# A change to a kernel

A Trainium2 kernel in Tile for eight cores. Each change is traced through the code before it is run; then its result is given, and at the end why.

## The inputs

From the reference program:

~~~python
kernel_name = 'mk_conv_seq_d1_conv_nchw512_aa349c'
_drawn_inputs = setup_float32
def setup_float32(seed: int = 0):
    np.random.seed(seed)
    _w = jnp.asarray
    def _rec_inputs():
        import jax
        import jax.numpy as jnp
        _gk = jax.random.key(0)
        x = -0.000125 + 0.9999 * jax.random.normal(jax.random.fold_in(_gk, 1), (4, 512, 128, 128), jnp.float32)
        return x
    x = _rec_inputs()
    def _L0_conv_setup():
        import jax, jax.numpy as jnp
        import numpy as np
        DIM = 512
        NB = 8
        BS = DIM // NB
        MODES = (64, 33)
        LAM = 0.01
        B, H, W = (4, 128, 128)
        def _complex_linear(zr, zi, wr, wi, br, bi):
            yr = jnp.einsum('bhwni,nij->bhwnj', zr, wr) - jnp.einsum('bhwni,nij->bhwnj', zi, wi) + br
            yi = jnp.einsum('bhwni,nij->bhwnj', zr, wi) + jnp.einsum('bhwni,nij->bhwnj', zi, wr) + bi
            return (yr, yi)
        def _softshrink(y, lam):
            return jnp.sign(y) * jnp.maximum(jnp.abs(y) - lam, 0.0)
        key = jax.random.key(0)
        ks = jax.random.split(key, 10)
        f32 = jnp.float32
        return {'x': jax.random.normal(ks[0], (B, DIM, H, W), dtype=f32), 'w1_real': jax.random.normal(ks[1], (NB, BS, BS), dtype=f32) * 0.02, 'w1_imag': jax.random.normal(ks[2], (NB, BS, BS), dtype=f32) * 0.02, 'b1_real': jax.random.normal(ks[3], (NB, BS), dtype=f32) * 0.02, 'b1_imag': jax.random.normal(ks[4], (NB, BS), dtype=f32) * 0.02, 'w2_real': jax.random.normal(ks[5], (NB, BS, BS), dtype=f32) * 0.02, 'w2_imag': jax.random.normal(ks[6], (NB, BS, BS), dtype=f32) * 0.02, 'b2_real': jax.random.normal(ks[7], (NB, BS), dtype=f32) * 0.02, 'b2_imag': jax.random.normal(ks[8], (NB, BS), dtype=f32) * 0.02, 'fuse_w': jax.random.normal(ks[9], (DIM, DIM), dtype=f32) * 0.02}
    _L0_conv_all = _L0_conv_setup()
    _L0_conv_in = {k: v for k, v in _L0_conv_all.items() if k in ('w1_real', 'w1_imag', 'b1_real', 'b1_imag', 'w2_real', 'w2_imag', 'b2_real', 'b2_imag', 'fuse_w', )}
    del _L0_conv_all
    return {
        "x": x,
        "L0_conv_w1_real": _L0_conv_in["w1_real"],
        "L0_conv_w1_imag": _L0_conv_in["w1_imag"],
        "L0_conv_b1_real": _L0_conv_in["b1_real"],
        "L0_conv_b1_imag": _L0_conv_in["b1_imag"],
        "L0_conv_w2_real": _L0_conv_in["w2_real"],
        "L0_conv_w2_imag": _L0_conv_in["w2_imag"],
        "L0_conv_b2_real": _L0_conv_in["b2_real"],
        "L0_conv_b2_imag": _L0_conv_in["b2_imag"],
        "L0_conv_fuse_w": _L0_conv_in["fuse_w"],
    }
def setup_float32(seed=0):
    import zlib
    import numpy as np
    out = dict(_drawn_inputs(seed))
    spreads = {}
    factors = {'L0_conv_w1_real': 8.0,
     'L0_conv_w1_imag': 8.0,
     'L0_conv_b1_real': 8.0,
     'L0_conv_b1_imag': 8.0,
     'L0_conv_w2_real': 8.0,
     'L0_conv_w2_imag': 8.0,
     'L0_conv_b2_real': 8.0,
     'L0_conv_b2_imag': 8.0}
    for name, (base, spread) in spreads.items():
        noise = np.random.default_rng([zlib.crc32(name.encode()), seed]).standard_normal(out[name].shape)
        drawn = base * np.exp(spread * noise) if base else spread * noise
        out[name] = jnp.asarray(drawn.astype(out[name].dtype))
    for name, factor in factors.items():
        out[name] = (out[name] * factor).astype(out[name].dtype)
    return out
def setup_inputs():
    return {k: jnp.asarray(v).astype(jnp.bfloat16) for k, v in setup_float32(0).items()}
~~~

## The kernel

This version passes the check below.

~~~python
from contextlib import ExitStack
import numpy as np
import ml_dtypes
from concourse import bass, mybir
from concourse.libnrt import PhysicalAddress, get_dma_mask_from_physical, logical_to_physical_core_id
ET = mybir.EngineType
ACT = mybir.ActivationFunctionType
ALU = mybir.AluOpType
BF = mybir.dt.bfloat16
F32 = mybir.dt.float32
GROUP = [list(range(8))]
LAM = 0.01
KW, KH = 33, 64
KWP = 5
def input_shard_spec():
    blk = (("core_a", "core_b", "hbm"), None, None)
    bias = (("core_a", "core_b", "hbm"), None)
    return {
        "L0_conv_w1_real": blk, "L0_conv_w1_imag": blk, "L0_conv_w2_real": blk, "L0_conv_w2_imag": blk,
        "L0_conv_b1_real": bias, "L0_conv_b1_imag": bias, "L0_conv_b2_real": bias, "L0_conv_b2_imag": bias,
    }
def _tables():
    n = np.arange(128)
    s = 1.0 / np.sqrt(128.0)
    th = 2 * np.pi * np.outer(n, np.arange(KH)) / 128
    tw = 2 * np.pi * np.outer(n, np.arange(KW)) / 128
    fh = np.concatenate([np.cos(th), -np.sin(th)], 1) * s
    fh2 = np.concatenate([np.concatenate([fh[p::2], fh[p::2]], 0) for p in (0, 1)], 1)
    fw = np.concatenate([np.cos(tw), np.sin(tw)], 1) * s
    ident = np.eye(128)
    c, i = np.cos(th).T * s, np.sin(th).T * s
    gri = np.concatenate([np.concatenate([c, -i], 0), np.concatenate([i, c], 0)], 1)
    gir = np.concatenate([np.concatenate([-i, c], 0), np.concatenate([c, i], 0)], 1)
    iw = np.zeros((128, 128))
    for kw in range(KW):
        a = (1.0 if kw == 0 else 2.0) * s
        iw[10 + 2 * kw] = a * np.cos(tw[:, kw])
        iw[11 + 2 * kw] = -a * np.sin(tw[:, kw])
    return np.concatenate([fh2, fw, ident, gri, gir, iw], 1).astype(ml_dtypes.bfloat16)
def _phys(arm, rank):
    return logical_to_physical_core_id(arm.logical - arm.logical % 8 + rank, arm.node_id_4)
def kernel(tc, ins, outs):
    nc = tc.nc
    out = outs[0]
    x = ins["x"]
    tab_d = nc.inline_tensor(_tables(), name="tab")
    pid = nc.partition_id()
    with ExitStack() as es:
        pool = lambda name, bufs, **k: es.enter_context(tc.tile_pool(name=name, bufs=bufs, **k))
        const = pool("const", 1)
        p_t1 = pool("t1", 1)
        p_ck = pool("ck", 2)
        p_ex = pool("ex", 1)
        p_mine = pool("mine", 4)
        ps_a = pool("psa", 4, space=bass.MemoryType.PSUM)
        ps_o = pool("pso", 2, space=bass.MemoryType.PSUM)
        ps_f = pool("psf", 1, space=bass.MemoryType.PSUM)
        tab = const.tile([128, tab_d.shape[1]], BF, name="tabs")
        fh, cw, sw, ident = tab[:, 0:256], tab[:, 256:289], tab[:, 289:322], tab[:, 322:450]
        gri, gir, iw = tab[:, 450:706], tab[:, 706:962], tab[0:80, 962:1090]
        xa = const.tile([128, 32, 2, 128], BF, name="xa")
        xs_t = [const.tile([128, 4, 2048], BF, name=f"xs{i}") for i in range(2)]
        stage = const.tile([128, 2048], BF, name="stage")
        NS = 3
        slots_t = [const.tile([128, 7, 1024], BF, name=f"slots{i}") for i in range(NS)]
        dr_t = [const.tile([128, 8, KWP * KH], BF, name=f"dr{i}") for i in range(2)]
        gd_t = [const.tile([80, 16, 512], BF, name=f"gd{i}") for i in range(2)]
        def load_xa(b, n=1):
            w = 32 // n
            for g in range(n):
                for half in range(2):
                    nc.sync.dma_start(
                        out=xa[64 * half:64 * half + 64, w * g:w * g + w, :, :].rearrange("p c r w -> p c (r w)"),
                        in_=x[b, bass.ds(pid * 64 + 32 * half + w * g, w), :, :].rearrange("c (p r) w -> p c (r w)", r=2))
        def load_xs(b):
            for ct in range(0, 4, 2):
                nc.sync.dma_start(
                    out=xs_t[b % 2][:, ct:ct + 2, :],
                    in_=x[b, 128 * ct:128 * ct + 256, bass.ds(pid * 16, 16), :].rearrange("(t c) h w -> c t (h w)", t=2))
        def piece(kind, b, p, skip0):
            buf = xa if kind == "xa" else xs_t[b % 2]
            if kind == "xa":
                nc.vector.memset(buf[:, 8 * p:8 * p + 8, 0, 0:1], 0.0)
            else:
                nc.vector.memset(buf[:, p, 0:1], 0.0)
            def go(rank):
                if kind == "xa":
                    for half in range(2):
                        c0 = rank * 64 + 32 * half + 8 * p
                        nc.sync.dma_start(
                            out=buf[64 * half:64 * half + 64, 8 * p:8 * p + 8, :, :].rearrange("p c r w -> p c (r w)"),
                            in_=x[b, bass.ds(c0, 8), :, :].rearrange("c (p r) w -> p c (r w)", r=2))
                else:
                    nc.sync.dma_start(
                        out=buf[:, p, :], in_=x[b, 128 * p:128 * p + 128, bass.ds(rank * 16, 16), :].rearrange("c h w -> c (h w)"))
            if skip0:
                for arm in tc.SwitchCoreId([ET.SP], n=128):
                    if arm.logical % 8:
                        go(arm.logical % 8)
            else:
                go(pid)
        feeds = []
        def feed_credit(kind, b):
            f = len(feeds)
            feeds.append((kind, b))
            buf = xa if kind == "xa" else xs_t[b % 2]
            first = 4 if kind == "xa" else 1
            for arm in tc.SwitchCoreId([ET.Pool], n=128):
                if arm.logical % 8 == 0:
                    masks = [get_dma_mask_from_physical(int(arm) % 128, _phys(arm, k)) for k in range(first, first + 4)]
                    total = sum(bin(m).count("1") for m in masks)
                    for i, m in enumerate(masks):
                        pa = PhysicalAddress.from_phys(_phys(arm, first + i), node_id=arm.node_id_4)
                        cc.remote_sem_update(s_fcredit[f], pid=pa.pnc, routing_id=pa.rid, release=[buf[:]] if i == 0 else [],
                                             dma_engine_mask=m, local_sem=l_fcredit)
                    cc.wait_inc(l_fcredit, total, block_collective=True)
        def feed():
            f = len(feeds) - 1
            kind, b = feeds[f]
            buf = xa if kind == "xa" else xs_t[b % 2]
            first = 4 if kind == "xa" else 1
            for arm in tc.SwitchCoreId([ET.Pool, ET.SP], n=128):
                rank = arm.logical % 8
                here, root = int(arm) % 128, _phys(arm, 0)
                q = rank - first
                if rank == 0:
                    total = sum(bin(get_dma_mask_from_physical(_phys(arm, k), here)).count("1") for k in range(first, first + 4))
                    cc.wait_inc(s_feed[f], total, acquire=[buf[:]])
                    continue
                mine = 0 <= q < 4
                if mine:
                    if kind == "xa":
                        for half in range(2):
                            c0 = 32 * half + 8 * q
                            nc.sync.dma_start(
                                out=stage[64 * half:64 * half + 64, :].rearrange("p (c f) -> p c f", c=8),
                                in_=x[b, c0:c0 + 8, :, :].rearrange("c (p r) w -> p c (r w)", r=2))
                    else:
                        nc.sync.dma_start(out=stage[:], in_=x[b, 128 * q:128 * q + 128, 0:16, :].rearrange("c h w -> c (h w)"))
                if mine:
                    mask = get_dma_mask_from_physical(here, root)
                    back = get_dma_mask_from_physical(root, here)
                    cc.wait_inc(s_fcredit[f], bin(back).count("1"), block_collective=True)
                    pa = PhysicalAddress.from_phys(root, node_id=arm.node_id_4)
                    src = stage[:].rearrange("p (c r w) -> p c r w", c=8, r=2) if kind == "xa" else stage[:]
                    dst = buf[:, 8 * q:8 * q + 8, :, :] if kind == "xa" else buf[:, q, :]
                    cc.remote_dma(dst, src, remote_sem=s_feed[f], pid=pa.pnc, routing_id=pa.rid, dma_engine_mask=mask, local_sem=l_feed[f])
        def feed_settle():
            f = len(feeds) - 1
            first = 4 if feeds[f][0] == "xa" else 1
            for arm in tc.SwitchCoreId([ET.Pool], n=128):
                if 0 <= arm.logical % 8 - first < 4:
                    mask = get_dma_mask_from_physical(int(arm) % 128, _phys(arm, 0))
                    cc.wait_inc(l_feed[f], bin(mask).count("1"), acquire_for_writing=[stage[:]], block_collective=True)
        flip = [0]
        def evict(o, i):
            flip[0] ^= 1
            if flip[0]:
                nc.scalar.copy(out=o, in_=i)
            else:
                nc.vector.tensor_copy(o, i)
        es.enter_context(tc.manual_schedule(engines={ET.PE, ET.Activation, ET.DVE, ET.SP, ET.Pool}))
        cc = es.enter_context(tc.collective(
            replica_groups=GROUP, shared_outs=[t[:] for t in slots_t + dr_t + gd_t + xs_t + [xa]], sems=8 * NS + 25))
        left = list(cc.sems)
        take = lambda n: [left.pop(0) for _ in range(n)]
        s_data = [take(7) for _ in range(NS)]
        s_credit, s_x1, s_x2 = take(NS), take(4), take(4)
        l_data, l_x, s_feed, s_fcredit = take(4), take(2), take(3), take(3)
        l_credit, l_fcredit = take(1)[0], take(1)[0]
        l_feed = take(3)
        BL = nc.gpsimd.remote_dma_broadcast_local_sem_inc
        open_x, open_g = [], []
        def settle_g():
            while open_g:
                src = open_g.pop()
                for arm in tc.SwitchCoreId([ET.Pool], n=128):
                    if arm.logical % 8:
                        cc.wait_inc(l_x[1], BL, acquire_for_writing=[src[:]], block_collective=True)
        def settle_x():
            while open_x:
                sem, src = open_x.pop()
                cc.wait_inc(sem, BL, acquire_for_writing=[src], block_collective=True)
        warm = const.tile([128, 1], F32, name="warm")
        nc.vector.memset(warm[:], 0.0)
        nc.scalar.activation(warm[:], warm[:], ACT.Gelu)
        nc.sync.dma_start(out=tab[:], in_=tab_d[:, :])
        fwt = [p_mine.tile([128, 2, 512], BF, name="mine") for _ in range(2)]
        for t in range(2):
            nc.sync.dma_start(out=fwt[t][:], in_=ins["L0_conv_fuse_w"][256 * t:256 * t + 256, :].rearrange("(t p) c -> p t c", p=128))
        load_xa(0, 4)
        w1 = const.tile([128, 128], BF, name="w1")
        w2 = const.tile([128, 128], BF, name="w2")
        bb = const.tile([128, 2], BF, name="bb")
        for w, r, i in ((w1, "L0_conv_w1_real", "L0_conv_w1_imag"), (w2, "L0_conv_w2_real", "L0_conv_w2_imag")):
            nc.gpsimd.dma_start(out=w[0:64, 0:64], in_=ins[r][0, :, :])
            nc.gpsimd.dma_start(out=w[64:128, 64:128], in_=ins[r][0, :, :])
            nc.gpsimd.dma_start(out=w[0:64, 64:128], in_=ins[i][0, :, :])
            nc.gpsimd.dma_start(out=w[64:128, 0:64], in_=ins[i][0, :, :])
        for col, r, i in ((0, "L0_conv_b1_real", "L0_conv_b1_imag"), (1, "L0_conv_b2_real", "L0_conv_b2_imag")):
            nc.gpsimd.dma_start(out=bb[0:64, col:col + 1], in_=ins[r][0, :].unsqueeze(1))
            nc.gpsimd.dma_start(out=bb[64:128, col:col + 1], in_=ins[i][0, :].unsqueeze(1))
        dd = const.tile([128, 8 * KWP, KH], BF, name="dd")
        nc.gpsimd.memset(dd[:], 0.0)
        for g in gd_t:
            nc.gpsimd.memset(g[0:10, :, :], 0.0)
        b1 = const.tile([128, 1], F32, name="b1")
        b2p = const.tile([128, 1], F32, name="b2p")
        b2m = const.tile([128, 1], F32, name="b2m")
        wt = const.tile([128, 4, 512], BF, name="wt")
        wn = const.tile([128, 2, 4, 512], BF, name="wn")
        def prep_small():
            for w in (w1, w2):
                nc.vector.tensor_scalar(out=w[64:128, 0:64], in0=w[64:128, 0:64], scalar1=-1.0, scalar2=None, op0=ALU.mult)
            nc.vector.tensor_copy(b1[:], bb[:, 0:1])
            nc.vector.tensor_scalar(out=b2p[:], in0=bb[:, 1:2], scalar1=-LAM, scalar2=None, op0=ALU.add)
            nc.vector.tensor_scalar(out=b2m[:], in0=bb[:, 1:2], scalar1=LAM, scalar2=None, op0=ALU.add)
        def prep_fuse(ct):
            sl = slice(128 * ct, 128 * ct + 128)
            ps = ps_a.tile([128, 512], F32, name="ps")
            for ot in range(4):
                o = slice(128 * ot, 128 * ot + 128)
                nc.tensor.matmul(ps[:, o], lhsT=fwt[ot // 2][:, ot % 2, sl], rhs=ident, start=True, stop=True)
            nc.scalar.copy(out=wn[:, 0, ct, :], in_=ps[:])
            nc.vector.tensor_copy(wt[:, ct, :], ps[:])
            nc.vector.tensor_tensor(out=wt[:, ct, sl], in0=ps[:, sl], in1=ident, op=ALU.add)
        def prep_swap():
            nc.sync.dma_start(out=wn[64:128, 1, :, :], in_=wn[0:64, 0, :, :])
            nc.sync.dma_start(out=wn[0:64, 1, :, :], in_=wn[64:128, 0, :, :])
        def s1(b):
            t1 = p_t1.tile([128, KH, 3, 64], BF, name="t1")
            def neg(q):
                nc.vector.tensor_scalar(out=t1[:, :, 2, 8 * q:8 * q + 8], in0=t1[:, :, 0, 8 * q:8 * q + 8], scalar1=-1.0, scalar2=None, op0=ALU.mult)
                nc.vector.tensor_scalar(out=t1[:, :, 2, 32 + 8 * q:40 + 8 * q], in0=t1[:, :, 0, 32 + 8 * q:40 + 8 * q], scalar1=-1.0, scalar2=None, op0=ALU.mult)
            def step(g):
                pa = [ps_a.tile([128, 4, 2, KH], F32, name="ps") for _ in range(2)]
                for j in range(4):
                    for r in range(2):
                        for half in range(2):
                            p = slice(64 * half, 64 * half + 64)
                            nc.tensor.matmul(pa[half][:, j, :, :], lhsT=xa[p, 4 * g + j, r, :], rhs=fh[p, 128 * r:128 * r + 128], start=r == 0, stop=r == 1)
                for half in range(2):
                    c = slice(32 * half + 4 * g, 32 * half + 4 * g + 4)
                    evict(t1[:, :, 0:2, c].rearrange("w k r c -> w r k c"), pa[half][:].rearrange("w c r k -> w r k c"))
                if g % 2:
                    neg(g // 2)
            return t1, [lambda g=g: step(g) for g in range(8)]
        def s2_mlp(b, t1):
            zs, hs = {}, {}
            def s2(g):
                ps = ps_a.tile([128, 8, KW], F32, name="ps")
                z = p_ck.tile([128, 8, KW], BF, name="z", bufs=4)
                for j in range(8):
                    kh = 8 * g + j
                    nc.tensor.matmul(ps[:, j, :], lhsT=t1[:, kh, 0:2, :], rhs=cw, start=True, stop=False)
                    nc.tensor.matmul(ps[:, j, :], lhsT=t1[:, kh, 1:3, :], rhs=sw, start=False, stop=True)
                nc.scalar.copy(out=z[:], in_=ps[:])
                zs[g] = z
            def l1(g):
                ps = ps_a.tile([128, 8, KW], F32, name="ps")
                h = p_ck.tile([128, 8, KW], BF, name="h", bufs=2)
                nc.tensor.matmul(ps[:], lhsT=w1[:], rhs=zs[g][:], start=True, stop=True)
                nc.scalar.activation(h[:], ps[:], ACT.Gelu, bias=b1[:], scale=1.0)
                hs[g] = h
            def l2(g):
                h = hs.pop(g)
                ps = ps_a.tile([128, 8, KW], F32, name="ps")
                r1 = p_ck.tile([128, 8, KW], BF, name="r1", bufs=2)
                r2 = p_ck.tile([128, 8, KW], BF, name="r2", bufs=3)
                nc.tensor.matmul(ps[:], lhsT=w2[:], rhs=h[:], start=True, stop=True)
                nc.scalar.activation(r1[:], ps[:], ACT.Relu, bias=b2p[:], scale=1.0)
                nc.vector.tensor_scalar(out=r2[:], in0=ps[:], scalar1=b2m[:], scalar2=0.0, op0=ALU.add, op1=ALU.min)
                hs["r", g] = r1, r2
            def diff(g):
                r1, r2 = hs["r", g]
                nc.vector.tensor_tensor(out=r2[:], in0=r2[:], in1=zs.pop(g)[:], op=ALU.subtract)
            def total(g):
                r1, r2 = hs.pop(("r", g))
                nc.vector.tensor_tensor(out=dd[:, KWP:KWP + KW, 8 * g:8 * g + 8].rearrange("c w h -> c h w"), in0=r1[:], in1=r2[:], op=ALU.add)
            def step(i):
                if i < 8:
                    s2(i)
                if 0 <= i - 1 < 8:
                    l1(i - 1)
                if 0 <= i - 2 < 8:
                    l2(i - 2)
                if 0 <= i - 3 < 8:
                    total(i - 3)
                if 0 <= i - 2 < 8:
                    diff(i - 2)
                if i == 9:
                    total(7)
            return [lambda i=i: step(i) for i in range(10)]
        def exchange1(b):
            dr = dr_t[b % 2]
            settle_x()
            inc = cc.remote_dma_broadcast_einops(
                dr[:], dd[:].rearrange("p (s k) h -> p s (k h)", s=8), remote_sem=s_x1[b], rearrange="R p S f -> S p R f", local_sem=l_x[0])
            open_x.append((l_x[0], dd[:]))
            cc.wait_inc(s_x1[b], inc, acquire=[dr[:]])
        def fuse(b):
            st = {}
            def fstep(k):
                dr = dr_t[b % 2]
                if k == 0:
                    st["gs"] = p_ex.tile([128, KWP * 2, 512], BF, name="gs")
                two = k + 1 < KWP
                px, py = [ps_a.tile([128, 512], F32, name="ps") if k == 2 else ps_f.tile([128, 512], F32, name=n) for n in ("px", "py")]
                lo, hi = slice(0, 64), slice(64, 128)
                for R in range(8):
                    s0, s1_ = slice(k * KH, k * KH + KH), slice((k + 1) * KH, (k + 2) * KH)
                    f = dict(start=R == 0, stop=R == 7)
                    nc.tensor.matmul(px[lo, :], lhsT=dr[lo, R, s0], rhs=wn[lo, R % 2, R // 2, :], **f)
                    nc.tensor.matmul(py[hi, :], lhsT=dr[hi, R, s0], rhs=wn[hi, 1 - R % 2, R // 2, :], **f)
                    if two:
                        nc.tensor.matmul(px[hi, :], lhsT=dr[lo, R, s1_], rhs=wn[lo, R % 2, R // 2, :], **f)
                        nc.tensor.matmul(py[lo, :], lhsT=dr[hi, R, s1_], rhs=wn[hi, 1 - R % 2, R // 2, :], **f)
                f0 = p_ck.tile([128, 512], BF, name="f0")
                nc.scalar.copy(out=f0[lo, :], in_=px[lo, :])
                nc.vector.tensor_copy(f0[hi, :], py[hi, :])
                st[k] = (f0, gri)
                if two:
                    f1 = p_ck.tile([128, 512], BF, name="f1")
                    nc.scalar.copy(out=f1[lo, :], in_=py[lo, :])
                    nc.vector.tensor_copy(f1[hi, :], px[hi, :])
                    st[k + 1] = (f1, gir)
            def gstep(k):
                f, tb = st[k]
                for ri in range(2):
                    ps = ps_a.tile([128, 512], F32, name="ps")
                    nc.tensor.matmul(ps[:], lhsT=tb[:, 128 * ri:128 * ri + 128], rhs=f[:], start=True, stop=True)
                    evict(st["gs"][:, 2 * k + ri, :], ps[:])
            def send():
                gd = gd_t[b % 2]
                settle_x()
                for arm in tc.SwitchCoreId([ET.Pool], n=128):
                    if arm.logical % 8:
                        cc.remote_dma_broadcast_einops(
                            gd[:], st["gs"][:], remote_sem=s_x2[b], rearrange="R (S a) j o -> S (R j) a o", local_sem=l_x[1])
                open_g.append(st["gs"])
                cc.wait_inc(s_x2[b], 14, acquire=[gd[:]])
            F = lambda k: (lambda: fstep(k))
            G = lambda *ks: (lambda: [gstep(k) for k in ks])
            return [F(0), F(2), G(0, 1), F(4), G(2, 3), G(4), send]
        def emit(b):
            st = {}
            def dense(i):
                ot, ch = i // 4, i % 4
                o = slice(128 * ot, 128 * ot + 128)
                ps = ps_o.tile([128, 512], F32, name="po")
                for ct in range(4):
                    nc.tensor.matmul(ps[:], lhsT=wt[:, ct, o], rhs=xs_t[b % 2][:, ct, 512 * ch:512 * ch + 512], start=ct == 0, stop=False)
                st[i] = ps
            def fin(i):
                ot, ch = i // 4, i % 4
                o = slice(128 * ot, 128 * ot + 128)
                gd = gd_t[b % 2]
                if ch % 2 == 0:
                    st["m"] = p_mine.tile([128, 1024], BF, name="mine")
                mine = st["m"]
                ps = st.pop(i)
                for r in range(4):
                    nc.tensor.matmul(ps[:, 128 * r:128 * r + 128], lhsT=gd[:, 4 * ch + r, o], rhs=iw, start=False, stop=r == 3)
                evict(mine[:, 512 * (ch % 2):512 * (ch % 2) + 512], ps[:])
                if ch % 2:
                    gather(b, ot, ch // 2, mine)
            def step(i):
                if i + 1 < 16 and i + 1 not in st:
                    dense(i + 1)
                fin(i)
            return [lambda: dense(0), lambda: dense(1)] + [lambda i=i: step(i) for i in range(16)]
        turn = [0]
        LAG = 2
        mines = []
        def gather(b, ot, hf, mine):
            n = turn[0]
            turn[0] += 1
            mines.append(mine)
            slots, data, credit = slots_t[n % NS], s_data[n % NS], s_credit[n % NS]
            for arm in tc.SwitchCoreId([ET.Pool, ET.SP], n=128):
                rank = arm.logical % 8
                here, root = int(arm) % 128, _phys(arm, 0)
                if rank == 0:
                    masks = [get_dma_mask_from_physical(here, _phys(arm, k)) for k in range(1, 8)]
                    if n >= NS:
                        if n > NS:
                            cc.wait_inc(l_credit, sum(bin(m).count("1") for m in masks), block_collective=True)
                        for k in range(1, 8):
                            pa = PhysicalAddress.from_phys(_phys(arm, k), node_id=arm.node_id_4)
                            cc.remote_sem_update(credit, pid=pa.pnc, routing_id=pa.rid, release=[slots[:]] if k == 1 else [],
                                                 dma_engine_mask=masks[k - 1], local_sem=l_credit)
                        if n == 31:
                            cc.wait_inc(l_credit, sum(bin(m).count("1") for m in masks), block_collective=True)
                    for k in range(1, 8):
                        got = bin(get_dma_mask_from_physical(_phys(arm, k), here)).count("1")
                        cc.wait_inc(data[k - 1], got, acquire=[slots[:, k - 1, :]])
                    for k in range(8):
                        h0 = 16 * k + 8 * hf
                        nc.sync.dma_start(
                            out=out[b, 128 * ot:128 * ot + 128, h0:h0 + 8, :].rearrange("c h w -> c (h w)"),
                            in_=mine[:] if k == 0 else slots[:, k - 1, :])
                else:
                    mask = get_dma_mask_from_physical(here, root)
                    if n >= NS:
                        back = get_dma_mask_from_physical(root, here)
                        cc.wait_inc(credit, bin(back).count("1"), block_collective=True)
                    if n >= LAG:
                        cc.wait_inc(l_data[(n - LAG) % 4], bin(mask).count("1"), acquire_for_writing=[mines[n - LAG][:]], block_collective=True)
                    pa = PhysicalAddress.from_phys(root, node_id=arm.node_id_4)
                    cc.remote_dma(slots[:, rank - 1, :], mine[:], remote_sem=data[rank - 1], pid=pa.pnc, routing_id=pa.rid, dma_engine_mask=mask,
                                  local_sem=l_data[n % 4])
                    if n == 31:
                        for m in (n - 1, n):
                            cc.wait_inc(l_data[m % 4], bin(mask).count("1"), acquire_for_writing=[mines[m][:]], block_collective=True)
        run = lambda fs: [f() for f in fs]
        def merge(*lists):
            at = sorted((((i + 0.5) / len(l), n, i) for n, l in enumerate(lists) for i in range(len(l))))
            return [lists[n][i] for _, n, i in at]
        def pieces(kind, b, skip0):
            return [lambda p=p: piece(kind, b, p, skip0) for p in range(4)]
        def pieces(kind, b, skip0):
            return [lambda p=p: piece(kind, b, p, skip0) for p in range(4)]
        for ct in range(4):
            prep_fuse(ct)
        t1, st = s1(0)
        run(st)
        prep_small()
        prep_swap()
        load_xa(1)
        load_xs(0)
        run(s2_mlp(0, t1))
        exchange1(0)
        run(pieces("xs", 1, False))
        t1, st = s1(1)
        run(st[0:2])
        e = emit(0)
        run(e[0:2])
        e = e[2:]
        run(fuse(0))
        run(st[2:])
        run(pieces("xa", 2, False))
        for b in range(4):
            if b < 3:
                mid = s2_mlp(b + 1, t1)
                if b == 0:
                    run(e[0:2])
                    run(merge(e[2:6], mid))
                else:
                    run(mid[0:3])
                    run(merge(e[0:6], mid[3:], pieces("xs", b + 1, True)))
                settle_g()
                exchange1(b + 1)
                if b > 0:
                    feed_settle()
                    feed_credit("xs", b + 1)
                if b < 2:
                    t1, st = s1(b + 2)
                    run(merge(e[6:9], st))
                else:
                    run(e[6:9])
                if b > 0:
                    feed()
                ld = pieces("xa", 3, True) if b == 0 else []
                run(merge(e[9:13], fuse(b + 1), ld))
                if b == 0:
                    feed_credit("xa", 3)
                run(e[13:14])
                if b == 0:
                    feed()
                run(e[14:15])
                e1 = emit(b + 1)
                e1[0]()
                run(e[15:])
                e = e1[2:]
            else:
                run(e)
        feed_settle()
        settle_g()
        settle_x()
~~~

## The check

Each version is built for the chip and then run in the instruction-level simulator with its race detector on. The run must end, and the outputs must be finite and agree with the reference within bounds. A version can fail by a data race, a semaphore race, a deadlock, NaN or inf, wrong values, a read of memory that it has not written, or a refusal by the build. The simulator fills memory that was never written with NaN and refuses most reads of bytes that still belong to an earlier tile. Tile gives a tile its slot at its first write; tiles of one tag take their slots in the order in which the code first writes them, while other ready work may be reordered; a deadlock over slots is found when the kernel is built. The race detector takes semaphore waits and drains, with what follows from them, as order. Queue order serves between TensorE's matmuls and transposes, except in the row-tile case below; on another engine it does not order a compute instruction's write after an earlier compute instruction's read, whatever the distance. It also counts as data races, when nothing orders them, two engines on one PSUM bank and 32-partition quadrant, reads included; two matmuls from different row tiles of one tiling mode into one bank and quadrant; and two Pool instructions in which different Q7 cores both read or both write the same 16 partitions, the cores being counted from each operand's start partition. A wait on an engine's compute instruction covers its earlier compute instructions. Most reads of SBUF or PSUM bytes last written under another tensor's name are refused, padding included.

## Change 1, to the kernel above

~~~diff
--- before.py
+++ after.py
@@ -161,22 +161,24 @@
                 nc.vector.tensor_copy(o, i)
         es.enter_context(tc.manual_schedule(engines={ET.PE, ET.Activation, ET.DVE, ET.SP, ET.Pool}))
         cc = es.enter_context(tc.collective(
-            replica_groups=GROUP, shared_outs=[t[:] for t in slots_t + dr_t + gd_t + xs_t + [xa]], sems=8 * NS + 25))
+            replica_groups=GROUP, shared_outs=[t[:] for t in slots_t + dr_t + gd_t + xs_t + [xa]], sems=8 * NS + 29))
         left = list(cc.sems)
         take = lambda n: [left.pop(0) for _ in range(n)]
         s_data = [take(7) for _ in range(NS)]
-        s_credit, s_x1, s_x2 = take(NS), take(4), take(4)
-        l_data, l_x, s_feed, s_fcredit = take(4), take(2), take(3), take(3)
+        s_credit, s_x1, s_x2 = take(NS), take(4), take(5)
+        l_data, l_x, s_feed, s_fcredit = take(4), take(2), take(4), take(4)
         l_credit, l_fcredit = take(1)[0], take(1)[0]
-        l_feed = take(3)
+        l_feed = take(4)
         BL = nc.gpsimd.remote_dma_broadcast_local_sem_inc
         open_x, open_g = [], []
         def settle_g():
             while open_g:
                 src = open_g.pop()
+                if src is None:
+                    continue
                 for arm in tc.SwitchCoreId([ET.Pool], n=128):
                     if arm.logical % 8:
-                        cc.wait_inc(l_x[1], BL, acquire_for_writing=[src[:]], block_collective=True)
+                        cc.wait_inc(l_x[1], BL * src[1], acquire_for_writing=[src[0][:]], block_collective=True)
         def settle_x():
             while open_x:
                 sem, src = open_x.pop()
@@ -215,15 +217,17 @@
             nc.vector.tensor_copy(b1[:], bb[:, 0:1])
             nc.vector.tensor_scalar(out=b2p[:], in0=bb[:, 1:2], scalar1=-LAM, scalar2=None, op0=ALU.add)
             nc.vector.tensor_scalar(out=b2m[:], in0=bb[:, 1:2], scalar1=LAM, scalar2=None, op0=ALU.add)
-        def prep_fuse(ct):
+        def prep(ct, plus):
             sl = slice(128 * ct, 128 * ct + 128)
             ps = ps_a.tile([128, 512], F32, name="ps")
             for ot in range(4):
                 o = slice(128 * ot, 128 * ot + 128)
                 nc.tensor.matmul(ps[:, o], lhsT=fwt[ot // 2][:, ot % 2, sl], rhs=ident, start=True, stop=True)
-            nc.scalar.copy(out=wn[:, 0, ct, :], in_=ps[:])
-            nc.vector.tensor_copy(wt[:, ct, :], ps[:])
-            nc.vector.tensor_tensor(out=wt[:, ct, sl], in0=ps[:, sl], in1=ident, op=ALU.add)
+            if plus:
+                evict(wt[:, ct, :], ps[:])
+                nc.vector.tensor_tensor(out=wt[:, ct, sl], in0=ps[:, sl], in1=ident, op=ALU.add)
+            else:
+                nc.scalar.copy(out=wn[:, 0, ct, :], in_=ps[:])
         def prep_swap():
             nc.sync.dma_start(out=wn[64:128, 1, :, :], in_=wn[0:64, 0, :, :])
             nc.sync.dma_start(out=wn[0:64, 1, :, :], in_=wn[64:128, 0, :, :])
@@ -264,11 +268,11 @@
                 hs[g] = h
             def l2(g):
                 h = hs.pop(g)
-                ps = ps_a.tile([128, 8, KW], F32, name="ps")
-                r1 = p_ck.tile([128, 8, KW], BF, name="r1", bufs=2)
-                r2 = p_ck.tile([128, 8, KW], BF, name="r2", bufs=3)
+                ps = ps_f.tile([128, 8, KW], F32, name="px" if g % 2 else "py")
+                r1 = dd[:, KWP:KWP + KW, 8 * g:8 * g + 8].rearrange("c w h -> c h w")
+                r2 = p_ck.tile([128, 8, KW], BF, name="r2", bufs=4)
                 nc.tensor.matmul(ps[:], lhsT=w2[:], rhs=h[:], start=True, stop=True)
-                nc.scalar.activation(r1[:], ps[:], ACT.Relu, bias=b2p[:], scale=1.0)
+                nc.scalar.activation(r1, ps[:], ACT.Relu, bias=b2p[:], scale=1.0)
                 nc.vector.tensor_scalar(out=r2[:], in0=ps[:], scalar1=b2m[:], scalar2=0.0, op0=ALU.add, op1=ALU.min)
                 hs["r", g] = r1, r2
             def diff(g):
@@ -276,7 +280,7 @@
                 nc.vector.tensor_tensor(out=r2[:], in0=r2[:], in1=zs.pop(g)[:], op=ALU.subtract)
             def total(g):
                 r1, r2 = hs.pop(("r", g))
-                nc.vector.tensor_tensor(out=dd[:, KWP:KWP + KW, 8 * g:8 * g + 8].rearrange("c w h -> c h w"), in0=r1[:], in1=r2[:], op=ALU.add)
+                nc.vector.tensor_tensor(out=r1, in0=r1, in1=r2[:], op=ALU.add)
             def step(i):
                 if i < 8:
                     s2(i)
@@ -298,50 +302,58 @@
                 dr[:], dd[:].rearrange("p (s k) h -> p s (k h)", s=8), remote_sem=s_x1[b], rearrange="R p S f -> S p R f", local_sem=l_x[0])
             open_x.append((l_x[0], dd[:]))
             cc.wait_inc(s_x1[b], inc, acquire=[dr[:]])
-        def fuse(b):
+        def fuse(b, parts=1):
+            W = 512 // parts
+            gs = []
             st = {}
-            def fstep(k):
+            lo, hi = slice(0, 64), slice(64, 128)
+            def fstep(part, k):
                 dr = dr_t[b % 2]
-                if k == 0:
-                    st["gs"] = p_ex.tile([128, KWP * 2, 512], BF, name="gs")
+                if not gs:
+                    gs.append(p_ex.tile([128, KWP * 2, 512], BF, name="gs"))
                 two = k + 1 < KWP
-                px, py = [ps_a.tile([128, 512], F32, name="ps") if k == 2 else ps_f.tile([128, 512], F32, name=n) for n in ("px", "py")]
-                lo, hi = slice(0, 64), slice(64, 128)
+                o = slice(W * part, W * part + W)
+                px, py = [ps_a.tile([128, W], F32, name="ps") if k == 2 else ps_f.tile([128, W], F32, name=n) for n in ("px", "py")]
                 for R in range(8):
                     s0, s1_ = slice(k * KH, k * KH + KH), slice((k + 1) * KH, (k + 2) * KH)
                     f = dict(start=R == 0, stop=R == 7)
-                    nc.tensor.matmul(px[lo, :], lhsT=dr[lo, R, s0], rhs=wn[lo, R % 2, R // 2, :], **f)
-                    nc.tensor.matmul(py[hi, :], lhsT=dr[hi, R, s0], rhs=wn[hi, 1 - R % 2, R // 2, :], **f)
+                    wlo, whi = wn[lo, R % 2, R // 2, o], wn[hi, 1 - R % 2, R // 2, o]
+                    nc.tensor.matmul(px[lo, :], lhsT=dr[lo, R, s0], rhs=wlo, **f)
+                    nc.tensor.matmul(py[hi, :], lhsT=dr[hi, R, s0], rhs=whi, **f)
                     if two:
-                        nc.tensor.matmul(px[hi, :], lhsT=dr[lo, R, s1_], rhs=wn[lo, R % 2, R // 2, :], **f)
-                        nc.tensor.matmul(py[lo, :], lhsT=dr[hi, R, s1_], rhs=wn[hi, 1 - R % 2, R // 2, :], **f)
-                f0 = p_ck.tile([128, 512], BF, name="f0")
+                        nc.tensor.matmul(px[hi, :], lhsT=dr[lo, R, s1_], rhs=wlo, **f)
+                        nc.tensor.matmul(py[lo, :], lhsT=dr[hi, R, s1_], rhs=whi, **f)
+                f0 = p_ck.tile([128, W], BF, name="f0")
                 nc.scalar.copy(out=f0[lo, :], in_=px[lo, :])
                 nc.vector.tensor_copy(f0[hi, :], py[hi, :])
-                st[k] = (f0, gri)
+                st[part, k] = (f0, gri)
                 if two:
-                    f1 = p_ck.tile([128, 512], BF, name="f1")
+                    f1 = p_ck.tile([128, W], BF, name="f1")
                     nc.scalar.copy(out=f1[lo, :], in_=py[lo, :])
                     nc.vector.tensor_copy(f1[hi, :], px[hi, :])
-                    st[k + 1] = (f1, gir)
-            def gstep(k):
-                f, tb = st[k]
+                    st[part, k + 1] = (f1, gir)
+            def gstep(part, k):
+                f, tb = st.pop((part, k))
                 for ri in range(2):
-                    ps = ps_a.tile([128, 512], F32, name="ps")
+                    ps = ps_a.tile([128, W], F32, name="ps")
                     nc.tensor.matmul(ps[:], lhsT=tb[:, 128 * ri:128 * ri + 128], rhs=f[:], start=True, stop=True)
-                    evict(st["gs"][:, 2 * k + ri, :], ps[:])
-            def send():
+                    evict(gs[0][:, 2 * k + ri, W * part:W * part + W], ps[:])
+            def send(part):
+                o = slice(W * part, W * part + W)
                 gd = gd_t[b % 2]
-                settle_x()
+                if part == 0:
+                    settle_x()
+                sem = s_x2.pop(0)
                 for arm in tc.SwitchCoreId([ET.Pool], n=128):
                     if arm.logical % 8:
                         cc.remote_dma_broadcast_einops(
-                            gd[:], st["gs"][:], remote_sem=s_x2[b], rearrange="R (S a) j o -> S (R j) a o", local_sem=l_x[1])
-                open_g.append(st["gs"])
-                cc.wait_inc(s_x2[b], 14, acquire=[gd[:]])
-            F = lambda k: (lambda: fstep(k))
-            G = lambda *ks: (lambda: [gstep(k) for k in ks])
-            return [F(0), F(2), G(0, 1), F(4), G(2, 3), G(4), send]
+                            gd[:, :, o], gs[0][:, :, o], remote_sem=sem, rearrange="R (S a) j o -> S (R j) a o", local_sem=l_x[1])
+                cc.wait_inc(sem, 14, acquire=[gd[:, :, o]])
+                open_g.append((gs[0], parts) if part == parts - 1 else None)
+            F = lambda p, k: (lambda: fstep(p, k))
+            G = lambda p, *ks: (lambda: [gstep(p, k) for k in ks])
+            return [f for p in range(parts) for f in
+                    [F(p, 0), F(p, 2), G(p, 0, 1), F(p, 4), G(p, 2, 3), G(p, 4), lambda p=p: send(p)]]
         def emit(b):
             st = {}
             def dense(i):
@@ -421,7 +433,7 @@
         def pieces(kind, b, skip0):
             return [lambda p=p: piece(kind, b, p, skip0) for p in range(4)]
         for ct in range(4):
-            prep_fuse(ct)
+            prep(ct, False)
         t1, st = s1(0)
         run(st)
         prep_small()
@@ -430,44 +442,52 @@
         load_xs(0)
         run(s2_mlp(0, t1))
         exchange1(0)
+        for ct in range(4):
+            prep(ct, True)
         run(pieces("xs", 1, False))
-        t1, st = s1(1)
-        run(st[0:2])
         e = emit(0)
         run(e[0:2])
         e = e[2:]
-        run(fuse(0))
-        run(st[2:])
-        run(pieces("xa", 2, False))
-        for b in range(4):
+        t1, st = s1(1)
+        run(fuse(0, 2))
+        run(st[0:2])
+        run(e[0:2])
+        run(merge(st[2:], e[2:4]))
+        run(pieces("xa", 2, True))
+        feed_credit("xa", 2)
+        run(e[4:5])
+        feed()
+        run(merge(e[5:9], s2_mlp(1, t1)))
+        settle_g()
+        exchange1(1)
+        t1, st = s1(2)
+        run(merge(e[9:11], st))
+        run(merge(e[11:14], fuse(1), pieces("xa", 3, True)))
+        feed_settle()
+        feed_credit("xa", 3)
+        run(e[14:15])
+        feed()
+        e1 = emit(1)
+        e1[0]()
+        run(e[15:])
+        e = e1[2:]
+        for b in range(1, 4):
             if b < 3:
                 mid = s2_mlp(b + 1, t1)
-                if b == 0:
-                    run(e[0:2])
-                    run(merge(e[2:6], mid))
-                else:
-                    run(mid[0:3])
-                    run(merge(e[0:6], mid[3:], pieces("xs", b + 1, True)))
+                run(mid[0:3])
+                run(merge(e[0:6], mid[3:], pieces("xs", b + 1, True)))
                 settle_g()
                 exchange1(b + 1)
-                if b > 0:
-                    feed_settle()
-                    feed_credit("xs", b + 1)
+                feed_settle()
+                feed_credit("xs", b + 1)
                 if b < 2:
                     t1, st = s1(b + 2)
                     run(merge(e[6:9], st))
                 else:
                     run(e[6:9])
-                if b > 0:
-                    feed()
-                ld = pieces("xa", 3, True) if b == 0 else []
-                run(merge(e[9:13], fuse(b + 1), ld))
-                if b == 0:
-                    feed_credit("xa", 3)
-                run(e[13:14])
-                if b == 0:
-                    feed()
-                run(e[14:15])
+                feed()
+                run(merge(e[9:13], fuse(b + 1)))
+                run(e[13:15])
                 e1 = emit(b + 1)
                 e1[0]()
                 run(e[15:])
~~~

### Trace

1. Hunks in order.
 - `sems` goes from 8*NS+25 to +29; `s_x2` 4→5, and `s_feed`, `s_fcredit`, `l_feed` 3→4 each.
 - `settle_g` takes `None` or `(gs, parts)` and waits `BL * parts`.
 - `prep_fuse` becomes `prep(ct, plus)`, touching `wn` or `wt` and reading `fwt`.
 - `l2` moves from `ps_a` to `ps_f` tags `px`/`py`; `r1` becomes a slice of `dd`; `r2` gets bufs 4; `total` runs in place.
 - `fuse(b, parts)` works on column halves of `wn`, `gs`, `gd`, with one semaphore per part.
 - The schedule of batches 0 and 1 is unrolled, and `xa` 2 now uses skip0 and a feed.

2. Semaphore count: 21 + 3 + 4 + 5 = 33; then 4 + 2 + 4 + 4 = 47; two single takes give 49; `l_feed` 4 gives 53. 8*3+29 = 53, so `left` empties exactly. Sends: fuse(0,2) pops two and fuse(1), fuse(2), fuse(3) one each, five in all. Feeds: xa2, xa3, xs2, xs3, four.

3. Feed pairing. `feed_credit("xa", 2)` is f=0 and its `feed()` follows `run(e[4:5])`. Next is `feed_settle()` on l_feed[0], then xa3 as f=1. At b=1 l_feed[1] is settled before xs2, at b=2 l_feed[2] before xs3, and the closing call settles l_feed[3]. Each refill of `stage` therefore has an earlier wait with `acquire_for_writing=[stage[:]]`. `l_fcredit` is drained inside every credit call.

4. Can xa2 arrive on rank 0 while s1(1) still reads `xa`? `run(merge(st[2:], e[2:4]))` emits the last s1(1) matmuls before `pieces("xa", 2, True)`. Its memsets write `xa`, and the credit carries `release=[buf[:]]`, so the senders get credit only after readers and memsets. `feed()` acquires `buf[:]` before s1(2) reads. The xa3 pieces come after `run(merge(e[9:11], st))`, which holds all of s1(2). Ranks 1 to 7 load locally under the `SwitchCoreId` arm. Rank 0 gets q = 0..3 from ranks 4..7, the four groups of eight columns.

5. `l_x[1]` with two sends: both parts add BL before a wait. `open_g` is [None, (gs, 2)]; `pop()` meets the tuple first and waits 2*BL, then skips None. No intermediate value is tested, so which send's increments arrive first does not matter. Later batches append `(gs, 1)` and are settled before the next exchange, hence before the next write of the single `gs` slot.

6. Part 1 writes `gs` columns 256..511 while part 0's transfer may still read 0..255. Is that a race? The slices `W * part:W * part + W` are disjoint bytes in every one of the ten rows. On the receiving side `gd[:, :, o]` is equally disjoint, with `s_x2.pop(0)` separate per part and a wait for 14 (seven senders, as before). The rearrange gives S=8, a=16, j=10, o=256, destination [80, 16, 256]; shapes agree. `fin` reads `gd` only after `run(fuse(0, 2))`, which includes both acquires.

7. `dr_t` and `gd_t` reuse. Exchange 2 overwrites dr_t[0] on a peer. A sender gets there only after waiting for exchange 1 from every rank, and each rank's exchange 1 data depends on TensorE work queued after its fuse(0). For gd_t[0], send(2) follows exchange 2, whose data follow all matmuls of e(0), since b=1 starts after `run(e[15:])`.

8. `dd` as Relu target. ScalarE now writes `dd` earlier than `total` did; could exchange1(0) still be reading it? `send(0)` calls `settle_x()`, with `acquire_for_writing` on `dd[:]`, before s2_mlp(1) is emitted. The same holds for fuse(1) before s2_mlp(2) and fuse(2) before s2_mlp(3). Relu output was bf16 already, so rounding is the same. `total` reads and writes identical addresses, both inputs starting at partition 0. The slices 8g..8g+7 are disjoint between trips.

9. `r2` life: trip i runs l2(i-2), total(i-3), diff(i-2), so at most two are live out of four. `zs` holds at most four: at trip 3, z0 was popped by diff(0) in trip 2.

10. PSUM: 4 + 2 + 2 tags of one bank is 8, unchanged. l2 tiles take 8*33*4 = 1056 bytes, inside one bank. py is used at even g, px at odd; l2(2) waits for both readers of l2(0), which follow at once. fuse is never merged with s2_mlp, so no interleaved hold of px/py arises. In `fstep`, px gets only row tile lo and py only hi, so two row tiles never meet in a bank. The PSUM page of the Trainium skill says a first matmul clears bits per bank and quadrant; the lo and hi column groups are in separate quadrants, so their groups may stay open together. At k=4, px[hi] and py[lo] are unwritten but also unread.

11. `prep(ct, True)` reads `fwt` after exchange1(0). Those two tiles hold two of four `mine` slots. The first emit tile is written in `fin(0)`, after these matmuls, so they release in time and no slot cycle forms. `wt` is first read by `dense(0)`, emitted after the four preps; `evict` to `wt` and the in-place diagonal add overlap, so Tile orders ScalarE before VectorE, and also serializes their reads of one bank. `wn[:, 0, :, :]` is complete before `prep_swap`.

12. Emit indices: e runs 0:2, 2:4, 4, 5:9, 9:11, 11:14, 14, 15; all sixteen steps once. At e[14] dense(15) is live and fin(14) frees a bank for `e1[0]`. `f0`/`f1` with two slots: F(p,0), F(p,2), then G(p,0,1) releases before F(p,4); part 1's F(0) follows G(2,3). Core order is uniform, so credit and data waits meet in sequence.

13. No fault was found. The riskiest access is ScalarE writing `dd` under an exchange, closed by `if part == 0: settle_x()`. Next comes the split `gd` transfer, closed by its own semaphore and disjoint columns. The version is expected to pass.

Verdict before the run: it passes the check (chance of passing: 80 in 100).

### Result

The version passed the check.

## Why change 1 passed

A near version failed with a data race:

~~~text
concourse.bass_interp.WorkerRaceCondition: Worker process crashed during simulation: 1 (exit code 1)
Worker 1 raised bass_rust.RaceCondition: Multi-core race on xa_126: prior op issued by core 0, current op issued by core 6 (detected on core 0)
WRITE(xa_126) without proper synchronization with prior op WRITE(xa_126) which is core 0 DVE instruction #97, but this WRITE is only synchronized with core 0 DVE instructions through #87.
Prior Instruction I-2611 : DVE Memset out=[dt.bfloat16@xa_126_set+4096:[[8192, 128], [256, 8]]] mode=Const constant=0  update:S[DVE_88]++1 layer=timed_kernel
[cut]
~~~

From that version to this one:

~~~diff
--- before.py
+++ after.py
@@ -454,6 +454,6 @@
         run(e[0:2])
         run(merge(st[2:], e[2:4]))
+        run(pieces("xa", 2, True))
         feed_credit("xa", 2)
-        run(pieces("xa", 2, True))
         run(e[4:5])
         feed()
~~~

The easiest break is on core 0, which now gets `xa` batch 2 from other cores: `feed_credit("xa", 2)` tells ranks 4 to 7 they may write, and core 0 itself still writes `xa` through the memsets in `piece`, `nc.vector.memset(buf[:, 8 * p:8 * p + 8, 0, 0:1], 0.0)`.

Here `run(pieces("xa", 2, True))` stands before `feed_credit("xa", 2)`. The credit's `release=[buf[:]]` therefore covers the memsets as well as the last s1(1) reads. Senders wait for the credit on `s_fcredit[f]` with `block_collective=True` before `cc.remote_dma`. With that flag the wait runs on Pool and holds this collective's later sends, where a plain `cc.wait_inc` would hold no engine, so their writes follow the memsets. This rule comes from the code and the message: a release covers only accesses issued before it.

The near version had the two lines swapped. Its memsets came after the release, and the message shows it: core 0's DVE instruction #97, Memset I-2611 on `xa_126`, is the prior op, while core 6's write is synchronized with core 0's DVE only through #87. Rank 6 has `q = rank - first` = 2, columns 16 to 23. The printed offset 4096 at 256 per column is column 16, so the Memset is piece p = 2, the very columns core 6 sends.

The trace in hindsight. The forecast was right. Step 4 decided it: it placed the memsets before the credit and named `release=[buf[:]]` as covering "readers and memsets"; the release of the near version covers the readers but not the memsets. Step 13 ranks other accesses as riskier ("The riskiest access is ScalarE writing `dd`"); the near run fails at the `xa` memsets instead, though the `dd` doubt is closed by `settle_x()` as stated. Recounted: 53 semaphores, five sends, four feeds, 1056 bytes, 2*BL for the two-part send; all hold. Step 9's "at most two are live" holds: at trip 3, l2(1) creates a tile while total(0) has yet to read its own. Step 11 is wrong in two details: `evict` alternates engines, so two of the four copies into `wt` run on VectorE rather than ScalarE, and the diagonal add is not in place, since it reads `ps[:, sl]` and `ident` and overwrites that block of `wt`. Its conclusion stands, because Tile keeps the overlapping writes to `wt` in the order of the code. The pass settles the doubts on split `gd` halves, `mine` slots and `px`/`py` for the simulator only; the chip is not run.

To carry over. When a buffer starts to be filled by remote cores, check that every local write to the bytes they fill, a small memset included, is issued before the signal whose `release` lets the senders go, or after the wait that acquires their data.
